# A change to a kernel

A Trainium2 kernel in Tile for eight cores. Each change is traced through the code before it is run; then its result is given, and at the end why.

## The inputs

From the reference program:

~~~python
kernel_name = 'mk_adj_ffn_d1_adj_r2_d6138a'
_drawn_inputs = setup_float32
def setup_float32(seed: int=0):
    np.random.seed(seed)
    _w = jnp.asarray
    def _rec_inputs():
        import jax
        import jax.numpy as jnp
        _gk = jax.random.key(0)
        x = -0.0005207 + 1.001 * jax.random.normal(jax.random.fold_in(_gk, 1), (4096, 128), jnp.float32)
        _w = (1.0 + jnp.arange(4096, dtype=jnp.float32)) ** (-0.5)
        _w = _w / _w.mean()
        _pij = jnp.clip(0.000976562 * _w[:, None] * _w[None, :], 0.0, 1.0)
        _a = jax.random.uniform(jax.random.fold_in(_gk, 2), (4096, 4096)) < _pij
        _a = jnp.logical_or(_a, jnp.swapaxes(_a, -1, -2))
        _a = jnp.logical_or(_a, jnp.eye(4096, dtype=bool))
        _af = _a.astype(jnp.float32)
        _af = _af * jax.random.uniform(jax.random.fold_in(_gk, 3), (4096, 4096), jnp.float32, 0.05, 2.05)
        adj = _af
        return (x, adj)
    x, adj = _rec_inputs()
    def _L0_gnn_setup():
        import jax, jax.numpy as jnp
        import numpy as np
        N = 4096
        D = 128
        CUTOFF = 1.0
        MU = 1.0
        SIGMA = 0.5
        def sensitivity(r, mu, sigma):
            return jnp.exp(-(1.0 / r - 1.0 / mu) ** 2 / (2.0 * sigma * sigma))
        key = jax.random.key(0)
        k_z, k_d, k_w = jax.random.split(key, 3)
        z = jax.random.normal(k_z, (N, D), dtype=jnp.float32)
        dist_matrix = jax.random.uniform(k_d, (N, N), dtype=jnp.float32) * 2.0 + 0.05
        W = jax.random.normal(k_w, (D, D), dtype=jnp.float32)
        B = jnp.zeros((D,), dtype=jnp.float32)
        return {'z': z, 'dist_matrix': dist_matrix, 'W': W, 'B': B}
    _L0_gnn_all = _L0_gnn_setup()
    _L0_gnn_in = {k: v for k, v in _L0_gnn_all.items() if k in ('W', 'B')}
    del _L0_gnn_all
    def _L0_ffn_setup():
        import jax, jax.numpy as jnp
        import numpy as np
        N_EXPERTS = 8
        TOP_K = 2
        key = jax.random.key(0)
        ks = jax.random.split(key, 5)
        B, T, C, E, H = (8, 1024, 128, 8, 341)
        scale = 1.0 / np.sqrt(C)
        return {'x': jax.random.normal(ks[0], (B, T, C), dtype=jnp.float32), 'router_w': jax.random.normal(ks[1], (E, C), dtype=jnp.float32) * scale, 'w1': jax.random.normal(ks[2], (E, H, C), dtype=jnp.float32) * scale, 'w2': jax.random.normal(ks[3], (E, C, H), dtype=jnp.float32) * (1.0 / np.sqrt(H)), 'w3': jax.random.normal(ks[4], (E, H, C), dtype=jnp.float32) * scale}
    _L0_ffn_all = _L0_ffn_setup()
    _L0_ffn_in = {k: v for k, v in _L0_ffn_all.items() if k in ('router_w', 'w1', 'w2', 'w3')}
    del _L0_ffn_all
    return {'x': x, 'adj': adj, 'L0_gnn_W': _L0_gnn_in['W'], 'L0_gnn_B': _L0_gnn_in['B'], 'L0_ffn_router_w': _L0_ffn_in['router_w'], 'L0_ffn_w1': _L0_ffn_in['w1'], 'L0_ffn_w2': _L0_ffn_in['w2'], 'L0_ffn_w3': _L0_ffn_in['w3']}
def setup_float32(seed=0):
    import zlib
    import numpy as np
    out = dict(_drawn_inputs(seed))
    spreads = {'L0_gnn_B': (0.0, 0.418)}
    factors = {}
    for name, (base, spread) in spreads.items():
        noise = np.random.default_rng([zlib.crc32(name.encode()), seed]).standard_normal(out[name].shape)
        drawn = base * np.exp(spread * noise) if base else spread * noise
        out[name] = jnp.asarray(drawn.astype(out[name].dtype))
    for name, factor in factors.items():
        out[name] = (out[name] * factor).astype(out[name].dtype)
    return out
def setup_inputs():
    return {k: jnp.asarray(v).astype(jnp.bfloat16) for k, v in setup_float32(0).items()}
~~~

## The kernel

This version passes the check below.

~~~python
import math
import concourse.bass as bass
from concourse import mybir
from concourse.kernels.custom_comms.operand import DstId, remote_transfer
from concourse.libnrt import PhysicalAddress, get_dma_mask_from_physical, logical_to_physical_core_id
from concourse.masks import make_identity
A = mybir.ActivationFunctionType
O = mybir.AluOpType
X = mybir.AxisListType.X
BF = mybir.dt.bfloat16
F16 = mybir.dt.float16
F32 = mybir.dt.float32
I16 = mybir.dt.int16
EG = mybir.EngineType
PSUM = bass.MemoryType.PSUM
GROUPS = [list(range(8))]
E, H, C = 8, 341, 128
HC = (128, 128, 85)
WSLOT = 2 * H + 3 * C
B0 = 1.0 / 18.03125
SUM = 8.5
LO_BITS = float(0x3D80)
BIG = 1152.0
BELOW1 = 1.0 - 2.0**-9
PE_SUM = (0, 1, 2)
SIGN = {0: 0, 1: 0, 2: 0, 5: 1024}
RT2 = math.sqrt(2.0)
GC = math.sqrt(math.pi) / 2
UNITS = [
    (0, 0, 512),
    (0, 512, 512),
    (0, 1024, 1024),
    (0, 2048, 2048),
    (1, 0, 2048),
    (1, 2048, 2048),
    (2, 0, 2048),
    (2, 2048, 2048),
    (3, 0, 2048),
    (3, 2048, 1024),
    (3, 3072, 1024),
]
NU = len(UNITS)
def input_shard_spec():
    m = ("core_a", "core_b", "hbm")
    return {
        "adj": (m, None),
        "x": (m, None),
        "L0_ffn_w1": (m, None, None),
        "L0_ffn_w2": (m, None, None),
        "L0_ffn_w3": (m, None, None),
    }
def kernel(tc, ins, outs):
    nc = tc.nc
    x, adj = ins["x"], ins["adj"]
    out = outs[0]
    V, S, G, T = nc.vector, nc.scalar, nc.gpsimd, nc.tensor
    with (
        tc.sbuf_pool(name="const", bufs=1) as cp,
        tc.sbuf_pool(name="adj", bufs=6) as ap,
        tc.sbuf_pool(name="work", bufs=3) as wp,
        tc.sbuf_pool(name="small", bufs=2) as sp,
        tc.tile_pool(name="psum", bufs=1, space=PSUM) as pp,
        tc.tile_pool(name="dram", bufs=1, space=bass.MemoryType.DRAM) as dp,
    ):
        def bank(nm, tag="t"):
            return pp.tile([128, 512], F32, name=nm, tag=tag, bufs={"t": 5, "acc": 2, "misc": 1}[tag])
        man = tc.manual_schedule(engines={EG.PE, EG.Activation, EG.DVE, EG.Pool})
        man.__enter__()
        xt = cp.tile([128, 4, C], BF, name="xt")
        adj4 = adj[:, :].rearrange("(p b) j -> b p j", b=4)
        rt = {}
        def load(u):
            b, c0, n = UNITS[u]
            rt[u] = ap.tile([128, n], BF, name=f"r{u}", tag="r")
            nc.sync.dma_start(out=rt[u][:], in_=adj4[b, :, c0 : c0 + n])
        load(0)
        nc.sync.dma_start(out=xt[:], in_=x[:, :].rearrange("(b p) f -> p b f", p=128))
        wg = cp.tile([128, C], BF, name="wg")
        S.dma_start(out=wg[:], in_=ins["L0_gnn_W"][:, :])
        bg = cp.tile([128, C], BF, name="bg")
        S.dma_start(out=bg[:], in_=ins["L0_gnn_B"][:].unsqueeze(0).to_broadcast([128, C]))
        w1 = cp.tile([128, 3, C], BF, name="w1")
        w3 = cp.tile([128, 3, C], BF, name="w3")
        w2 = cp.tile([128, H], BF, name="w2")
        rw = cp.tile([8, C], BF, name="rw")
        for u in range(1, 5):
            load(u)
        for wt, nm in ((w1, "L0_ffn_w1"), (w3, "L0_ffn_w3")):
            nc.sync.dma_start(out=wt[:, 0:2, :], in_=ins[nm][0, 0:256, :].rearrange("(k p) c -> p k c", p=128))
            nc.sync.dma_start(out=wt[0:85, 2, :], in_=ins[nm][0, 256:341, :])
        nc.sync.dma_start(out=w2[:], in_=ins["L0_ffn_w2"][0, :, :])
        nc.sync.dma_start(out=rw[:], in_=ins["L0_ffn_router_w"][:, :])
        load(5)
        xr = cp.tile([128, 4, C], BF, name="xr")
        nc.sync.dma_start(out=xr[:], in_=x[:, :].rearrange("(p b) f -> p b f", b=4))
        for u in range(6, NU):
            load(u)
        ident = cp.tile([128, 128], BF, name="ident")
        make_identity(nc, ident[:])
        identf = cp.tile([128, 128], F16, name="identf")
        G.tensor_copy(identf[:], ident[:])
        cen = cp.tile([128, 128], BF, name="cen")
        V.tensor_scalar(out=cen[:], in0=ident[:], scalar1=-1.0 / C, scalar2=None, op0=O.add)
        zeros = cp.tile([128, 512], BF, name="zeros")
        V.memset(zeros[:], 0.0)
        sumt = cp.tile([128, 1], F32, name="sumt")
        G.memset(sumt[:], SUM)
        identm = cp.tile([128, 128], BF, name="identm")
        V.tensor_scalar(out=identm[:], in0=ident[:], scalar1=-BIG / 2, scalar2=None, op0=O.mult)
        ident85 = cp.tile([128, 128], BF, name="ident85")
        V.tensor_scalar(out=ident85[:], in0=ident[:], scalar1=SUM, scalar2=None, op0=O.mult)
        mhalf = cp.tile([128, 4], F32, name="mhalf")
        G.memset(mhalf[:], -0.5)
        half = cp.tile([128, 8], F32, name="half")
        G.memset(half[:], 0.5)
        epst = cp.tile([128, 1], F32, name="epst")
        G.memset(epst[:], 1e-5)
        warm = cp.tile([128, 1], F32, name="warm")
        S.activation(warm[:], epst[:], A.Derivative_Erf)
        mine = cp.tile([128, 4, C], BF, name="mine")
        msg = cp.tile([128, 8, 4, C], BF, name="msg")
        wmine = cp.tile([128, WSLOT], BF, name="wmine")
        wall = cp.tile([128, 8, WSLOT], BF, name="wall")
        allo = cp.tile([128, 8, 4, C], BF, name="allo")
        G.memset(wmine[:, 2 * H + 2 * C :], 0.0)
        G.memset(allo[:].rearrange("p r b f -> p (r b f)").bitcast(F32), 0.0)
        ccm = tc.collective(replica_groups=GROUPS, shared_outs=[msg[:], wall[:], allo[:]], sems=4)
        cc = ccm.__enter__()
        mv = cp.tile([128, 4, 2], F32, name="mv")
        ve1 = cp.tile([128, 4], F32, name="ve1")
        rs1 = cp.tile([128, 4], F32, name="rs1")
        wc = cp.tile([128, C], BF, name="wc")
        xtT = cp.tile([128, 512], BF, name="xtT")
        mraw = cp.tile([128, 4, C], BF, name="mraw")
        def message():
            sts = [cp.tile([128, V.BN_STATS_DIM], F32, name=f"st{b}") for b in range(4)]
            for b in range(4):
                V.bn_stats(out=sts[b][:], in_=xt[:, b, :])
            for b in range(4):
                V.bn_aggr(out=mv[:, b, :], in_=sts[b][:])
            G.tensor_scalar(out=ve1[:], in0=mv[:, :, 1], scalar1=1.0, scalar2=1e-5, op0=O.mult, op1=O.add)
            G.tensor_tensor(out=rs1[:], in0=ve1[:], in1=mhalf[:], op=O.pow)
            warm_pe(3)
            wcp = bank("wcp", "misc")
            T.matmul(wcp[:, 0:C], cen[:], wg[:], start=True, stop=True)
            S.copy(wc[:], wcp[:, 0:C])
            xp = bank("xp")
            xpb = xp[:].bitcast(BF)[:, 0:512]
            for b in range(4):
                T.transpose(xpb[:, b * 128 : (b + 1) * 128], xt[:, b, :], ident[:])
            S.copy(xtT[:], xpb)
            warm_pe(2)
            mp = bank("mp")
            for b in range(4):
                T.matmul(mp[:, b * C : (b + 1) * C], xtT[:, b * 128 : (b + 1) * 128], wc[:], start=True, stop=True)
            return mp
        def message_act(mp):
            for b in range(4):
                S.activation(mraw[:, b, :], mp[:, b * C : (b + 1) * C], A.Copy, scale=rs1[:, b : b + 1])
        def message_out():
            V.tensor_tensor(
                out=mine[:], in0=mraw[:], in1=bg[:].unsqueeze(1).to_broadcast([128, 4, C]), op=O.add
            )
        y0s, ts, gs, ms, y1s = {}, {}, {}, {}, {}
        def st_t(u):
            st_y0(u)
            st_t2(u)
        def st_y0(u):
            b, c0, n = UNITS[u]
            r = rt[u]
            y0s[u] = wp.tile([128, n], BF, name=f"y0_{u}", tag="y0")
            V.tensor_scalar(
                out=y0s[u][:].bitcast(I16), in0=r[:].bitcast(I16), scalar1=LO_BITS, scalar2=-1.0, op0=O.max, op1=O.mult
            )
        def st_t2(u):
            b, c0, n = UNITS[u]
            ts[u] = wp.tile([128, n], F16, name=f"t_{u}", tag="t")
            V.tensor_tensor(out=ts[u][:], in0=rt[u][:], in1=y0s[u][:], op=O.mult)
        def warm_pe(k):
            for _ in range(k):
                w = bank("warm")
                T.matmul(w[:], zeros[:, 0:128], zeros[:], start=True, stop=True)
        def psplit(u):
            n = UNITS[u][2]
            return 0 if u == 2 else n if n < 2048 else 1536 if u == 8 else 1152 if u > 4 else 1024
        def st_g(u):
            n = UNITS[u][2]
            h = n // 2
            p = psplit(u)
            y1s[u] = wp.tile([128, n], F16, name=f"y1_{u}", tag="y1", bufs=4)
            if u in PE_SUM:
                gs[u] = ts[u]
                for c in range(p, n, 512):
                    q = slice(c, c + 512)
                    G.tensor_tensor(out=y1s[u][:, q], in0=ts[u][:, q], in1=y0s[u][:, q], op=O.mult)
                return
            gs[u] = wp.tile([128, n], F16, name=f"g_{u}", tag="g")
            h = n if u == NU - 1 else 1152 if 5 <= u <= 8 else h
            if u in (4, NU - 1):
                V.tensor_scalar(out=gs[u][:, 0:h], in0=ts[u][:, 0:h], scalar1=1.0, scalar2=SUM, op0=O.mult, op1=O.add)
            else:
                S.activation(gs[u][:, 0:h], ts[u][:, 0:h], A.Identity, bias=sumt[:])
            if h < n:
                G.tensor_scalar(out=gs[u][:, h:n], in0=ts[u][:, h:n], scalar1=1.0, scalar2=SUM, op0=O.mult, op1=O.add)
            if p < n:
                G.tensor_tensor(out=y1s[u][:, p:n], in0=gs[u][:, p:n], in1=y0s[u][:, p:n], op=O.mult)
        def st_y(u):
            n = UNITS[u][2]
            h = psplit(u)
            if h == 0:
                return
            V.tensor_tensor(out=y1s[u][:, 0:h], in0=gs[u][:, 0:h], in1=y0s[u][:, 0:h], op=O.mult)
        def st_sign(u):
            n = UNITS[u][2]
            ms[u] = wp.tile([128, n], BF, name=f"m_{u}", tag="m", bufs=4)
            k = SIGN.get(u, n)
            if k < n:
                S.activation(ms[u][:, k:], rt[u][:, k:], A.Sign, bias=-BELOW1)
        def st_m(u):
            k = SIGN.get(u, UNITS[u][2])
            if k:
                V.tensor_scalar(
                    out=ms[u][:, 0:k], in0=rt[u][:, 0:k], scalar1=1.0, scalar2=-BIG, op0=O.is_ge, op1=O.mult
                )
        wTs = {}
        def st_T(u, qs=None):
            b, c0, n = UNITS[u]
            for q in range(n // 512) if qs is None else qs:
                sgn = q * 512 >= SIGN.get(u, n)
                tp = bank(f"tp{u}_{q}")
                for j in range(4):
                    s = slice(q * 512 + j * 128, q * 512 + (j + 1) * 128)
                    d = tp[:, j * 128 : (j + 1) * 128]
                    T.matmul(d, y1s[u][:, s], identf[:], start=True, stop=False)
                    if u in PE_SUM:
                        T.matmul(d, y0s[u][:, s], ident85[:], start=False, stop=False)
                    T.matmul(d, ms[u][:, s], identm[:] if sgn else ident[:], start=False, stop=True)
                wT = cp.tile([128, 512], BF, name=f"wT{u}_{q}")
                S.activation(
                    wT[:], tp[:], A.Derivative_Erf, bias=RT2 * (B0 * BIG / 2 - 1.0) if sgn else -RT2, scale=-B0 * RT2
                )
                wTs[b, c0 // 512 + q] = wT
        def st_main(u):
            b, c0, n = UNITS[u]
            for q in range(n // 512):
                main(b, c0 // 512 + q)
        accs = {}
        def main(b, k):
            if k == 0:
                accs[b] = bank(f"acc{b}", "acc")
            for j in range(4):
                T.matmul(
                    accs[b][:, 0:C], wTs[b, k][:, j * 128 : (j + 1) * 128], msg[:, k, j, :],
                    start=k == 0 and j == 0, stop=k == 7 and j == 3,
                )
        x2 = cp.tile([128, 4, C], F32, name="x2")
        xn = cp.tile([128, 4, C], BF, name="xn")
        xT = cp.tile([128, 4, 128], BF, name="xT")
        lg = cp.tile([128, 4, 8], F32, name="lg")
        rwT = cp.tile([128, 8], BF, name="rwT")
        mv2, rs2 = {}, {}
        def ln2a_steps(b):
            V.scalar_tensor_tensor(
                out=x2[:, b, :], in0=accs[b][:, 0:C], scalar=GC, in1=xr[:, b, :], op0=O.mult, op1=O.add
            )
            yield
            st = sp.tile([128, V.BN_STATS_DIM], F32, tag="st")
            V.bn_stats(out=st[:], in_=x2[:, b, :])
            yield
            mv2[b] = cp.tile([128, 2], F32, name=f"mv2_{b}")
            V.bn_aggr(out=mv2[b][:], in_=st[:])
            ve = sp.tile([128, 1], F32, tag="ve")
            G.tensor_scalar(out=ve[:], in0=mv2[b][:, 1:2], scalar1=1.0, scalar2=1e-5, op0=O.mult, op1=O.add)
            rs2[b] = cp.tile([128, 1], F32, name=f"rs2_{b}")
            G.tensor_tensor(out=rs2[b][:], in0=ve[:], in1=mhalf[:, 0:1], op=O.pow)
        def ln2a(b):
            for _ in ln2a_steps(b):
                pass
        def ln2b(b):
            V.tensor_scalar(
                out=xn[:, b, :], in0=x2[:, b, :], scalar1=mv2[b][:, 0:1], scalar2=rs2[b][:], op0=O.subtract, op1=O.mult
            )
        tbs = {}
        def tr(b, evac=True):
            tbs[b] = bank(f"xnT{b}", "misc")
            tbb = tbs[b][:].bitcast(BF)[:, 0:128]
            T.transpose(tbb, xn[:, b, :], ident[:])
            if evac:
                trc(b)
        def trc(b):
            S.copy(xT[:, b, :], tbs[b][:].bitcast(BF)[:, 0:128])
        def lgp(b):
            T.matmul(tbs[b][:, 256:264], xT[:, b, :], rwT[:], start=True, stop=True)
        def lgc(b):
            V.tensor_copy(lg[:, b, :], tbs[b][:, 256:264])
        gates = cp.tile([128, 4, 8], BF, name="gates")
        sh = [128, 2, 8]
        def gate(g):
            bs = slice(2 * g, 2 * g + 2)
            def t(nm, shape=sh):
                return cp.tile(shape, F32, name=f"{nm}_{g}")
            top, d, mk, ex, ge = t("top"), t("d"), t("mk"), t("ex"), t("ge")
            zs, ss, dn, rd = (t(nm, [128, 2]) for nm in ("zs", "ss", "dn", "rd"))
            z = t("z")
            for b in range(2):
                V.max(out=top[:, b, :], in_=lg[:, 2 * g + b, :])
                V.tensor_tensor(
                    out=d[:, b, :], in0=top[:, b, 0:1].to_broadcast([128, 8]), in1=lg[:, 2 * g + b, :], op=O.subtract
                )
                G.tensor_tensor(out=z[:, b, :], in0=d[:, b, :], in1=half[:], op=O.pow)
                yield
            V.tensor_tensor(out=mk[:], in0=lg[:, bs, :], in1=top[:, :, 1:2].to_broadcast(sh), op=O.is_ge)
            yield
            S.activation(ex[:], z[:], A.Derivative_Erf)
            yield
            V.tensor_tensor(out=ge[:], in0=ex[:], in1=mk[:], op=O.mult)
            V.tensor_reduce(out=zs[:], in_=ex[:], axis=X, op=O.add)
            yield
            V.tensor_reduce(out=ss[:], in_=ge[:], axis=X, op=O.add)
            yield
            V.scalar_tensor_tensor(out=dn[:], in0=zs[:], scalar=1e-9, in1=ss[:], op0=O.mult, op1=O.add)
            yield
            V.reciprocal(rd[:], dn[:])
            yield
            V.tensor_tensor(out=gates[:, bs, :], in0=ge[:], in1=rd[:].unsqueeze(2).to_broadcast(sh), op=O.mult)
        def gate_pool(g):
            bs = slice(2 * g, 2 * g + 2)
            def t(nm, shape=sh):
                return cp.tile(shape, F32, name=f"{nm}_{g}")
            top, d, mk, ex, ge = t("top"), t("d"), t("mk"), t("ex"), t("ge")
            th, num, den, rec = t("th"), t("num"), t("den"), t("rec")
            zs, ss, ze, dn, rd = (t(nm, [128, 2]) for nm in ("zs", "ss", "ze", "dn", "rd"))
            V.max(out=top[:, 0, :], in_=lg[:, 2 * g, :])
            yield
            V.max(out=top[:, 1, :], in_=lg[:, 2 * g + 1, :])
            V.tensor_tensor(out=d[:], in0=lg[:, bs, :], in1=top[:, :, 0:1].to_broadcast(sh), op=O.subtract)
            V.tensor_tensor(out=mk[:], in0=lg[:, bs, :], in1=top[:, :, 1:2].to_broadcast(sh), op=O.is_ge)
            S.activation(th[:], d[:], A.Tanh, scale=0.5)
            G.tensor_scalar(out=den[:], in0=th[:], scalar1=-1.0, scalar2=1.0, op0=O.mult, op1=O.add)
            G.tensor_scalar(out=num[:], in0=th[:], scalar1=1.0, scalar2=1.0, op0=O.mult, op1=O.add)
            yield
            V.reciprocal(rec[:], den[:])
            G.tensor_tensor(out=ex[:], in0=num[:], in1=rec[:], op=O.mult)
            G.tensor_tensor(out=ge[:], in0=ex[:], in1=mk[:], op=O.mult)
            yield
            V.tensor_reduce(out=zs[:], in_=ex[:], axis=X, op=O.add)
            V.tensor_reduce(out=ss[:], in_=ge[:], axis=X, op=O.add)
            G.tensor_scalar(out=ze[:], in0=zs[:], scalar1=1e-9, scalar2=0.0, op0=O.mult, op1=O.add)
            G.tensor_tensor(out=dn[:], in0=ze[:], in1=ss[:], op=O.add)
            yield
            V.reciprocal(rd[:], dn[:])
            V.tensor_tensor(out=gates[:, bs, :], in0=ge[:], in1=rd[:].unsqueeze(2).to_broadcast(sh), op=O.mult)
        fin = cp.tile([128, 4, C], BF, name="fin")
        XG, H1, H3, SL, HH, Y = {}, {}, {}, {}, {}, {}
        def xtg(g):
            return xT[:, 2 * g : 2 * g + 2, :].rearrange("p b f -> p (b f)")
        gbs = {}
        def gate_dma(g, q0):
            ne = E - 2 * q0
            tp = bank(f"gt{g}", "misc")[:].bitcast(BF)
            for b in range(2):
                T.transpose(tp[0:ne, b * 128 : (b + 1) * 128], gates[:, 2 * g + b, 2 * q0 :], ident[:])
            gT = cp.tile([ne, 256], BF, name=f"gT{g}")
            S.copy(gT[:], tp[0:ne, 0:256])
            gb = cp.tile([128, ne, 256], BF, name=f"gb{g}")
            for e in range(ne):
                nc.sync.dma_start(out=gb[:, e, :], in_=gT[e : e + 1, :].unsqueeze(1).to_broadcast([1, 128, 256]))
            gbs[g] = gb[:], q0
        GS = {}
        def xg_mul(g, q, eng, src):
            XG[g, q] = wp.tile([128, 2, 256], BF, name=f"xg{g}_{q}", tag="xg", bufs=5)
            eng.tensor_tensor(out=XG[g, q][:], in0=src, in1=xtg(g).unsqueeze(1).to_broadcast([128, 2, 256]), op=O.mult)
        def xg_dma(g, q, eng):
            gb, q0 = gbs[g]
            xg_mul(g, q, eng, gb[:, 2 * (q - q0) : 2 * (q - q0) + 2, :])
        def gate_pe(g, q, by_act=False):
            gp = bank(f"gp{g}_{q}", "misc")
            for e in range(2):
                for b in range(2):
                    o = (e * 2 + b) * 128
                    T.matmul(
                        gp[:, o : o + 128],
                        gates[:, 2 * g + b, 2 * q + e : 2 * q + e + 1].to_broadcast([128, 128]),
                        ident[:], start=True, stop=True,
                    )
            GS[g, q] = gp
            if by_act:
                GS[g, q] = wp.tile([128, 512], BF, name=f"gs{g}_{q}", tag="gs", bufs=2)
                S.copy(GS[g, q][:], gp[:])
        def xg_pe(g, q):
            xg_mul(g, q, V, GS[g, q][:].rearrange("p (e t) -> p e t", e=2))
        def m_h1_pe(g, i):
            q, k = divmod(i, 3)
            n, o = HC[k], k * 128
            h1 = bank(f"h1_{g}_{i}")
            for e in range(2):
                T.matmul(
                    h1[0:n, e * 256 : (e + 1) * 256], wall[:, 2 * q + e, o : o + n], xtg(g), start=True, stop=True
                )
            H1[g, i] = h1
        def m_h1(g, i):
            m_h1_pe(g, i)
            m_h1_act(g, i)
        def m_h1_act(g, i):
            n = HC[i % 3]
            h1 = H1[g, i]
            s = wp.tile([128, 512], BF, name=f"s_{g}_{i}", tag="s", bufs=5)
            S.activation(s[0:n, :], h1[0:n, :], A.Silu)
            SL[g, i] = s
        def m_h3(g, i):
            q, k = divmod(i, 3)
            n, o = HC[k], H + k * 128
            h3 = bank(f"h3_{g}_{i}")
            for e in range(2):
                T.matmul(
                    h3[0:n, e * 256 : (e + 1) * 256], wall[:, 2 * q + e, o : o + n], XG[g, q][:, e, :],
                    start=True, stop=True,
                )
            H3[g, i] = h3
        def m_mul(g, i):
            n = HC[i % 3]
            h3 = H3[g, i]
            h = wp.tile([128, 512], BF, name=f"h_{g}_{i}", tag="h", bufs=6)
            w = 256 if (g, i) == (1, 11) else 512
            for c in range(0, 512, w):
                V.tensor_tensor(
                    out=h[0:n, c : c + w], in0=h3[0:n, c : c + w], in1=SL[g, i][0:n, c : c + w], op=O.mult
                )
            HH[g, i] = h
        def m_w2(g, i):
            q, k = divmod(i, 3)
            n = HC[k]
            if i == 0:
                Y[g] = bank(f"y{g}", "acc")
                T.matmul(Y[g][:, 0:256], zeros[0:1, 0:128], zeros[0:1, 0:256], start=True, stop=False, skip_group_check=True)
            for e in range(2):
                for b in range(2):
                    T.matmul(
                        Y[g][:, b * C : (b + 1) * C], HH[g, i][0:n, e * 256 + b * 128 : e * 256 + (b + 1) * 128],
                        wall[0:n, 2 * q + e, 2 * H + k * C : 2 * H + (k + 1) * C],
                        start=False, stop=i == 11 and e == 1, skip_group_check=True,
                    )
        def m_out(g):
            bs = slice(2 * g, 2 * g + 2)
            V.tensor_tensor(
                out=fin[:, bs, :], in0=Y[g][:, 0:256].rearrange("p (b f) -> p b f", b=2), in1=x2[:, bs, :], op=O.add
            )
        def weights():
            for wt, o in ((w1, 0), (w3, H)):
                tp = bank("wtp")
                tpb = tp[:].bitcast(BF)
                for k, n in enumerate(HC):
                    T.transpose(tpb[:, k * 128 : k * 128 + n], wt[0:n, k, :], ident[0:n, 0:n])
                S.copy(wmine[:, o : o + H], tpb[:, 0:H])
            yield
            tp = bank("wtp2")
            tpb = tp[:].bitcast(BF)[:, 0:384].rearrange("p (k c) -> p k c", k=3)
            for k, n in enumerate(HC):
                T.transpose(tpb[0:n, k, :], w2[:, k * 128 : k * 128 + n], ident[:])
            w2o = wmine[:, 2 * H :].rearrange("p (k c) -> p k c", k=3)
            S.copy(w2o[:, 0:2, :], tpb[:, 0:2, :])
            S.copy(w2o[0:85, 2, :], tpb[0:85, 2, :])
            rp = bank("rp", "misc")
            rpb = rp[:].bitcast(BF)[:, 0:8]
            T.transpose(rpb, rw[:], ident[0:8, 0:8])
            S.copy(rwT[:], rpb)
        def bcast(dst, src, sem):
            inc = cc.remote_dma_broadcast_einops(dst, src, remote_sem=sem, repeat="R p f -> S p R f")
            cc.wait_inc(sem, inc, acquire=[dst])
        def to_rank0(b0, nb, sem):
            for arm in tc.SwitchCoreId([EG.Pool], n=256):
                first = arm.logical - arm.logical % 8
                phys = [logical_to_physical_core_id(first + r, arm.node_id_4, trn_type="TRN2") for r in range(8)]
                rank = phys.index(arm.pa.phys)
                masks = [get_dma_mask_from_physical(p, phys[0]) for p in phys]
                if rank == 0:
                    cc.wait_inc(sem, sum(m.bit_count() for m in masks[1:]), acquire=[allo[:, 1:8, b0 : b0 + nb, :]])
                else:
                    to = PhysicalAddress.from_phys(phys[0])
                    cc.remote_dma_fused(
                        [
                            remote_transfer(
                                dst_ids=[DstId(rid=to.rid, pnc=to.pnc)], dma_engine_mask=masks[rank],
                                remote_sem=sem.sem, src=fin[:, b0 : b0 + nb, :], dst=allo[:, rank, b0 : b0 + nb, :],
                            )
                        ]
                    )
        outv = out[:, :].rearrange("(c p b) f -> p c b f", p=128, b=4)
        def store(b0, nb, eng):
            bs = slice(b0, b0 + nb)
            nc.sync.dma_start(out=outv[:, 0, bs, :], in_=fin[:, bs, :])
            nc.sync.dma_start(out=outv[:, 1:4, bs, :], in_=allo[:, 1:4, bs, :])
            eng.dma_start(out=outv[:, 4:8, bs, :], in_=allo[:, 4:8, bs, :])
        st_t(0)
        st_g(0)
        mp = message()
        st_sign(0)
        st_sign(1)
        st_t(1)
        st_y(0)
        warm_pe(1)
        st_g(1)
        st_y0(2)
        message_act(mp)
        st_T(0)
        warm_pe(2)
        st_t2(2)
        st_sign(2)
        st_g(2)
        st_y(1)
        message_out()
        bcast(msg[:].rearrange("p r b f -> p r (b f)"), mine[:].rearrange("p b f -> p (b f)"), cc.sems[0])
        st_T(1)
        warm_pe(3)
        gA = gate(0)
        for u in range(3, NU):
            if u != 5:
                st_y0(u)
            if u in (7, 9):
                next(l2)
            st_y(u - 1)
            if u in (7, 9):
                next(l2, None)
            if u == 5:
                st_y0(u)
            st_sign(u)
            st_t2(u)
            if u == 10:
                lgc(1)
                next(gA)
            st_g(u)
            st_m(u)
            if u == 9:
                st_T(8, (0, 1))
                lgc(0)
                ln2b(1)
                tr(1)
                next(gA)
                st_T(8, (2, 3))
                lgp(1)
            else:
                st_T(u - 1)
            if u == 10:
                st_y(NU - 1)
                next(gA)
                next(gA)
                st_T(NU - 1)
            if u == 3:
                wts = weights()
                next(wts)
            if u == 4:
                next(wts, None)
                bcast(wall[:], wmine[:], cc.sems[1])
            for v in {4: (0, 1, 2), 10: ()}.get(u, (u - 2,) if u > 4 else ()):
                st_main(v)
            if u == 6:
                l2 = ln2a_steps(0)
                next(l2)
            if u == 7:
                ln2b(0)
                tr(0)
            if u == 8:
                lgp(0)
                l2 = ln2a_steps(1)
                next(l2)
        for _ in gA:
            pass
        gate_dma(0, 2)
        for i in range(3):
            m_h1(0, i)
        gate_pe(0, 0)
        st_main(NU - 3)
        xg_pe(0, 0)
        ln2a(2)
        m_h3(0, 0)
        gate_pe(0, 1, True)
        st_main(NU - 2)
        m_h3(0, 1)
        st_main(NU - 1)
        gB = gate_pool(1)
        l3 = ln2a_steps(3)
        steps = [(g, i) for g in range(2) for i in range(12)]
        for n, (g, i) in enumerate(steps):
            if n == 11:
                xg_pe(1, 0)
            m_mul(g, i)
            if n == 1:
                ln2b(2)
                xg_pe(0, 1)
                next(l3)
            if n == 2:
                next(l3)
                next(l3, None)
                xg_dma(0, 2, G)
            if n == 4:
                ln2b(3)
                lgc(2)
                xg_dma(0, 3, G)
            if n == 5:
                next(gB)
            if n == 6:
                lgc(3)
                next(gB)
            if n in (7, 8):
                next(gB)
            if n == 9:
                for _ in gB:
                    pass
                gate_dma(1, 3)
            if n == 11:
                xg_dma(1, 3, G)
            if n == 13:
                m_out(0)
                xg_pe(1, 1)
            if n == 16:
                xg_pe(1, 2)
            if 0 < n < 21 and n not in (5, 11, 14):
                m_h3(*steps[n + 1])
            if n == 10:
                gate_pe(1, 0)
            if n == 20:
                m_h3(*steps[22])
            if n == 21:
                m_h3(*steps[23])
            if n + 3 < 24:
                m_h1(*steps[n + 3])
            if n >= 1:
                m_w2(*steps[n - 1])
            if n in (5, 11, 14):
                m_h3(*steps[n + 1])
            if n == 1:
                tr(2)
            if n == 3:
                lgp(2)
            if n == 4:
                tr(3)
            if n == 5:
                lgp(3)
            if n == 12:
                gate_pe(1, 1, True)
            if n == 14:
                gate_pe(1, 2, True)
            if n == 13:
                to_rank0(0, 2, cc.sems[2])
                store(0, 2, nc.sync)
        m_w2(1, 11)
        m_out(1)
        to_rank0(2, 2, cc.sems[3])
        store(2, 2, S)
        man.__exit__(None, None, None)
        ccm.__exit__(None, None, None)
~~~

## The check

Each version is built for the chip and then run in the instruction-level simulator with its race detector on. The run must end, and the outputs must be finite and agree with the reference within bounds. A version can fail by a data race, a semaphore race, a deadlock, NaN or inf, wrong values, a read of memory that it has not written, or a refusal by the build. The simulator fills memory that was never written with NaN and refuses most reads of bytes that still belong to an earlier tile. Tile gives a tile its slot at its first write; tiles of one tag take their slots in the order in which the code first writes them, while other ready work may be reordered; a deadlock over slots is found when the kernel is built.

## Change 1, to the kernel above

~~~diff
--- before.py
+++ after.py
@@ -364,7 +364,7 @@
             S.copy(gT[:], tp[0:ne, 0:256])
             gb = cp.tile([128, ne, 256], BF, name=f"gb{g}")
             for e in range(ne):
-                nc.sync.dma_start(out=gb[:, e, :], in_=gT[e : e + 1, :].unsqueeze(1).to_broadcast([1, 128, 256]))
+                nc.sync.dma_start(out=gb[:, e, :].unsqueeze(0), in_=gT[e : e + 1, :].unsqueeze(1).to_broadcast([1, 128, 256]))
             gbs[g] = gb[:], q0
         GS = {}
         def xg_mul(g, q, eng, src):
~~~

### Trace

1. The diff has one hunk, in `gate_dma`. The destination of each gate broadcast changes from `gb[:, e, :]`, shape [128, 256], to `gb[:, e, :].unsqueeze(0)`, shape [1, 128, 256]. It touches the SBUF tiles `gb0` and `gb1` on the sync queue. The source `gT[e : e + 1, :].unsqueeze(1).to_broadcast([1, 128, 256])` is unchanged. No PSUM bank, semaphore, tag or size changes.

2. Shapes and trips. `gate_dma(0, 2)` has `ne = E - 2 * q0` = 4, so `gb` is [128, 4, 256] bf16: a row is 1024 elements, or 2048 bytes. Trips are e = 0, 1, 2, 3. `gate_dma(1, 3)` has ne = 2, with a row of 512 elements, or 1024 bytes, and trips e = 0, 1. Source and destination each count 1 × 128 × 256 = 32768 elements, before and after. The count closes, and the ranks now agree as well.

3. Is the source legal? Dim 0 of `gT[e : e + 1, :]` is one partition, e. The next dim has step 0 and count 128; the last is 256 contiguous elements. A source may repeat elements. Its partition stays in dim 0, so the source side closes.

4. Is the new destination the same set of bytes? Before, dim 0 stepped one row with count 128, so it named partitions 0 to 127, each receiving 256 elements at offset e × 256. After `unsqueeze(0)`, dim 0 has count 1, and the step of one row with count 128 is in dim 1. On paper, with flat partition-times-row indexing, the bytes are identical. The Trainium skill's DMA page says otherwise for an SBUF-side pattern: the partition comes from dim 0 alone, and later steps that span whole partitions are applied inside that partition's row, so data lands in unrelated SBUF bytes. It also says such a pattern can build and run. Its exemption, a destination walked through a DGE shape register, is not visible here: the offset and shape are Python constants.

5. Following that rule for g = 0, e = 0: all 128 runs start on partition 0. Run 0 lands at bytes 0 to 511 of `gb0`'s row. Run 1 lands 2048 bytes later, already past the tile's 2048-byte row. Run 63 is at 129024 bytes and run 127 at 127 × 2048 = 260096 bytes. The SBUF page gives 224 KiB active per partition, which is 229376 bytes, so the last runs are beyond the partition wherever `gb0` starts. For e = 3 the start moves by 1536 bytes, with the same excess.

6. For g = 1 the step is 1024 bytes and run 127 is at 130048 bytes. Whether that leaves the partition depends on the placement, which is not printed. It does leave `gb1`'s row after run 0 and lands over other tiles in partition 0.

7. Who then writes partitions 1 to 127 of `gb0`? The only writer is the changed line. `xg_dma(0, 2, G)` at n == 2 reads `gb[:, 2 * (q - q0) : 2 * (q - q0) + 2, :]` through `G.tensor_tensor(out=XG[g, q][:], in0=src, ...)` over 128 partitions. `gb0` comes from `cp` with its own name and has no memset, so 127 partitions are unwritten at that read. `xg_dma(0, 3, G)` at n == 4 and `xg_dma(1, 3, G)` at n == 11 repeat it.

8. Could the unit leading dim be dropped before lowering, restoring partitions in dim 0? No printed line does so, and the source depends on its own unit dim 0 being kept as the partition. The handling of unit dims is in unseen code; this leaves a chance of a pass, and another of a build refusal for an illegal partition step.

9. Would ordering hide or change the fault? The Pool read of `gb` follows the DMA only through the dependency on that tile. Waiting for completion does not fill partitions that the transfer never addresses. The PE-made gates of `gate_pe` use `GS`, not `gb`, so the unwritten read does not touch them: it starts at pair q = 2 of g = 0.

10. Ranking: the first fault met is the destination of the g = 0 broadcast, which runs outside its tile and past the partition's end. Next is the Pool read of never-written `gb0` partitions. Both are the same memory-access class. A builder refusal is the nearest alternative, and flattened unit dims would give a pass. The forecast is an out-of-bounds access or unwritten read.

Verdict before the run: it reads memory that it has not written, or goes out of bounds (chance of passing: 27 in 100).

### Result

The version was refused by the build.

~~~text
ValueError: I-925: neuron-cc cannot compile the DMA traced at kernel.py:439. Its destination access pattern on gb0_924 is [[1, 1], [1024, 128], [1, 256]] ([step, count] in elements, after Bass reshaped it to match the other side), starting at element 0. Dim 0 has a step of 1, but dim 0 on SB visits partitions, which are 1024 elements apart in this tensor. To stay inside one partition, make that partition dim 0 with a count of 1 and put the steps in later dims, for example tile[p : p + 1, :].rearrange("o (a b) -> o a b", b=...). To visit several partitions, step a multiple of 1024 elements, or issue one DMA for each step of dim 0.
~~~

## Trying a fix

Step 4 found the partitions moved out of dim 0, and step 8 named the refusal. I-925 prints that layout for `gb0_924`: `[1, 1]` in dim 0, the 1024-element partition step in dim 1. A repair needs partitions in dim 0; here the destination keeps its third dimension.

~~~diff
--- before.py
+++ after.py
@@ -365,5 +365,5 @@
             gb = cp.tile([128, ne, 256], BF, name=f"gb{g}")
             for e in range(ne):
-                nc.sync.dma_start(out=gb[:, e, :].unsqueeze(0), in_=gT[e : e + 1, :].unsqueeze(1).to_broadcast([1, 128, 256]))
+                nc.sync.dma_start(out=gb[:, e, :].unsqueeze(1), in_=gT[e : e + 1, :].unsqueeze(1).to_broadcast([1, 128, 256]))
             gbs[g] = gb[:], q0
         GS = {}
~~~

The destination becomes [128, 1, 256] with the 1024-element step in dim 0, so all 128 partitions are written again; `gb1` follows with 512. Both sides have rank 3 and 32768 elements in the same order. The new risk is that [128, 1, 256] is refused against [1, 128, 256], though the passing kernel already paired unequal shapes. No tile, queue or size changes, so a pass is more likely. Chance of passing: 73 in 100.

The patched version passed the check.

The pass confirms that the build accepts `gb[:, e, :].unsqueeze(1)` and that outputs hold in the simulator; it was not run on a chip. The patch cures the fault: dim 0 again walks the 128 partitions. Both sides keep rank 3, but the change's equal shapes are given up, [128, 1, 256] against [1, 128, 256]. No order is added, and no other printed line needs mending.

## Why change 1 failed

The deciding rule comes from the build's message: dim 0 of an SBUF pattern visits partitions, so its step must be a whole number of rows. Here `unsqueeze(0)` gave dim 0 a step of 1 where a row of `gb0` is 1024 elements, and moved the row step to dim 1. The Trainium skill's DMA page also takes partitions from dim 0 alone, but its example, `(k p) f -> p k f`, keeps a row step there and, the page says, builds. Before the change, `out=gb[:, e, :]` protected the line, since its dim 0 was the 128 partitions.

The trace in hindsight. Step 4 had the right place and the right dim rule, and gave dim 1 its row step, but gave dim 0 only as "dim 0 has count 1" and never wrote down its step. It then took from the DMA page that such a pattern "can build and run", though the page's example steps a row in dim 0. Writing [[?, 1], [1024, 128], [1, 256]] would have put the legality of dim 0 in question before any byte was moved.

Step 2's "the ranks now agree as well" is true but settles little: equal ranks and counts say nothing of which dim carries partitions. Step 8 did name a refusal for an illegal partition step, but step 10 ranked an out-of-bounds access above it.

The arithmetic of steps 5 and 6 is right, yet no program was built to perform those accesses. The unwritten read of step 7 is absent from the patched version, whose `ne` transfers together fill all 128 partitions of `gb`.

To carry over. When `unsqueeze` or a rearrange is added to the SBUF side of a DMA, write its pattern as [step, count] pairs and check that dim 0 still steps whole partitions. Treat a dim 0 with another step as a matter for the build first, before tracing bytes.
